# A change to a kernel

A Trainium2 kernel in raw Bass for eight cores. Each change is traced through the code before it is run; then its result is given, and at the end why.

## The inputs

From the reference program:

~~~python
kernel_name = 'mk_recurrent_d1_jaxref_1024_c9a68d'
def setup_inputs(seed: int = 0):
    np.random.seed(seed)
    _w = jnp.asarray
    def _L0_attn_setup():
        import jax, jax.numpy as jnp
        import numpy as np
        B, L, E, H, G, W, D = (2, 4096, 1024, 16, 2, 256, 64)
        def _rope(q, k, sin, cos):
            qe, qo = (q[..., ::2], q[..., 1::2])
            ke, ko = (k[..., ::2], k[..., 1::2])
            q_rot = jnp.concatenate([qe * cos - qo * sin, qe * sin + qo * cos], axis=-1)
            k_rot = jnp.concatenate([ke * cos - ko * sin, ke * sin + ko * cos], axis=-1)
            return (q_rot, k_rot)
        key = jax.random.key(seed)
        ks = jax.random.split(key, 8)
        kv_dim = E // (H // G)
        s = 0.02
        return {'x': jax.random.normal(ks[0], (B, L, E), jnp.float32), 'Wq1': jax.random.normal(ks[1], (E, E), jnp.float32) * s, 'Wq2': jax.random.normal(ks[2], (E, E), jnp.float32) * s, 'Wk1': jax.random.normal(ks[3], (E, kv_dim), jnp.float32) * s, 'Wk2': jax.random.normal(ks[4], (E, kv_dim), jnp.float32) * s, 'Wv': jax.random.normal(ks[5], (E, kv_dim), jnp.float32) * s, 'Wout': jax.random.normal(ks[6], (E, E), jnp.float32) * s, 'bout': jnp.zeros((E,), jnp.float32), 'lq1': jnp.full((D,), 0.1, jnp.float32), 'lk1': jnp.full((D,), 0.1, jnp.float32), 'lq2': jnp.full((D,), -0.1, jnp.float32), 'lk2': jnp.full((D,), -0.1, jnp.float32)}
    _L0_attn_in = _L0_attn_setup()
    def _L0_ffn_setup():
        import jax, jax.numpy as jnp
        import numpy as np
        DIM = 1024
        HIDDEN = 3072
        SCALE = 1.0 / 127.0
        def _dequant(w_int, dtype):
            return w_int.astype(dtype) * jnp.asarray(SCALE, dtype)
        key = jax.random.key(seed)
        k_x, k_g, k_u, k_d = jax.random.split(key, 4)
        x = jax.random.normal(k_x, (4, 2048, DIM), dtype=jnp.float32)
        w_gate = jax.random.randint(k_g, (HIDDEN, DIM), -127, 128, dtype=jnp.int32)
        w_up = jax.random.randint(k_u, (HIDDEN, DIM), -127, 128, dtype=jnp.int32)
        w_down = jax.random.randint(k_d, (DIM, HIDDEN), -127, 128, dtype=jnp.int32)
        return {'x': x, 'w_gate': w_gate, 'w_up': w_up, 'w_down': w_down}
    _L0_ffn_in = _L0_ffn_setup()
    _d = {
        "L0_attn_x": _L0_attn_in["x"],
        "L0_attn_Wq1": _L0_attn_in["Wq1"],
        "L0_attn_Wq2": _L0_attn_in["Wq2"],
        "L0_attn_Wk1": _L0_attn_in["Wk1"],
        "L0_attn_Wk2": _L0_attn_in["Wk2"],
        "L0_attn_Wv": _L0_attn_in["Wv"],
        "L0_attn_Wout": _L0_attn_in["Wout"],
        "L0_attn_bout": _L0_attn_in["bout"],
        "L0_attn_lq1": _L0_attn_in["lq1"],
        "L0_attn_lk1": _L0_attn_in["lk1"],
        "L0_attn_lq2": _L0_attn_in["lq2"],
        "L0_attn_lk2": _L0_attn_in["lk2"],
        "L0_ffn_w_gate": _L0_ffn_in["w_gate"],
        "L0_ffn_w_up": _L0_ffn_in["w_up"],
        "L0_ffn_w_down": _L0_ffn_in["w_down"],
    }
    _x0 = _d["L0_attn_x"]
    _d["L0_attn_x"] = jax.random.normal(jax.random.fold_in(jax.random.key(seed), 1), (2, 16384, 1024), dtype=_x0.dtype)
    del _x0
    return _d
~~~

## The kernel

This version passes the check below. Parts that the changes do not touch are left out, as marked.

~~~python
import numpy as np
from contextlib import ExitStack
import concourse.bass as bass
import concourse.mybir as mybir
from concourse.bass_utils import run_bass_kernel_spmd
F32 = mybir.dt.float32
BF16 = mybir.dt.bfloat16
I32 = mybir.dt.int32
AF = mybir.ActivationFunctionType
ALU = mybir.AluOpType
AX = mybir.AxisListType
B, L, E, H, G, W, D = 2, 16384, 1024, 16, 2, 256, 64
HID = 3072
NCORE = 8
QPC = 4096
NW = 16
AW = 2176
ACH = AW // 128
EPS = 1e-5
HALF127 = 0.5 / 127.0
CY = 0.25 / 127.0 ** 3
BLK = [(0, 512), (512, 512), (1024, 512), (1536, 512), (2048, 128)]
XSLOT = [0, 1, 2, 0, 1]
PBS = ([(0, j) for j in range(6)] + [(1, j) for j in range(6)]
# ... lines 25 to 27 left out
NPB = len(PBS)
PB_OF = {bj: i for i, bj in enumerate(PBS)}
V_AFTER = {14: 0, 17: 1, 26: 2, 35: 3, 37: 4}
T_BEFORE = {2: 4, 3: 5, 4: 6, 5: 7, 10: 8, 12: 9, 14: 10, 16: 11, 19: 12, 21: 13, 23: 14, 25: 15, 26: 16,
            28: 17, 30: 18, 32: 19, 34: 20, 36: 21, 38: 22, 40: 23, 42: 24}
T_OF = {ch: i for i, ch in T_BEFORE.items()}
ST_AFTER = {0: 5, 1: 6, 2: 7}
ST_AFTER.update({T_OF[ch] - 4: ch for ch in range(8, 25)})
TAB_AT = {3: 2, 16: 3, 19: 4}
CAST_AT = {34: 0, 37: 1, 40: 2, 43: 3}
WDC_AT = {12: 0, 17: 1, 22: 2, 27: 3, 32: 4}
WDC_BEAT = {40: 5, 52: 6, 64: 7}
WO_BEAT = 24
Q_AT = {22 + 2 * n: divmod(n, 4) for n in range(8)}
# ... lines 42 to 44 left out
    for ch in range(4):
# ... lines 46 to 55 left out
AUX, NAUX = _aux_numbers()
def _store_counts():
    tot, out = [0, 0, 0, 0], []
    for i, (b, j) in enumerate(PBS):
        tot[i % 4] += 16 * (8 if j == 8 else 1)
        out.append(tot[i % 4])
    return out, tot
EO_AFTER, EO_ALL = _store_counts()
def _x_slots():
    seen, slots, nth = [0, 0, 0, 0], [], []
    for ch in range(17 + 32):
        s = ch % 4 if ch < NP1 else (ch - NP1) % 2
        seen[s] += 1
        slots.append(s)
        nth.append(seen[s])
    return slots, nth
XS, XN = _x_slots()
BEATS = []
for _g in range(4):
    for _m in range(24):
        for _h in range(2):
            BEATS += [("G", _g, _m, _h), ("U", _g, _m, _h)]
    for _h in range(2):
        for _i in range(8):
            _m = _i if _h == 0 else 7 - _i
            BEATS += [("D0", _g, _m, _h), ("D1", _g, _m, _h), ("D2", _g, _m, _h), ("O", _g, _m, _h)]
NB = len(BEATS)
NU = 256
NQD = NU // 4
RL, RA, RT = 3, 6, 7
LV = lambda q: {14: 13, 15: 11, 31: 13}.get(q, 16)
def ub(u):
    if u < 64:
        return (15 * u) // 8
    return 121 + (49 * (u - u % 2 - 64)) // 20 + 2 * (u % 2)
U_AT = {}
for _u in range(NU):
    U_AT.setdefault(ub(_u), []).append(_u)
SCORES_AT = {}
for _u in range(NU):
    SCORES_AT.setdefault(ub(_u - 1) if _u >= 64 and _u % 2 else ub(_u), []).append(_u)
V_AT = {}
for _q in range(NQD):
    _b = ub(4 * _q + 3) + LV(_q)
    V_AT.setdefault(next((x for x in (_b, _b - 1, _b - 2) if x in SCORES_AT), _b), []).append(_q)
def _tenants():
    ffn, ring, by_beat, by_quad = 0, [], {}, {}
    for b in range(NB + 20):
        for q in V_AT.get(b, []):
            by_quad[q] = len(ring)
            ring.append(("a", q + 1))
        if b < NB and BEATS[b][0] in ("G", "U", "D0", "O"):
            by_beat[b] = (len(ring), ffn)
            ring.append(("d", ffn + 1))
            ffn += 1
    return ring, by_beat, by_quad, ffn
RING, RB, RQ, NFF = _tenants()
TH_OF, _n = {}, 0
# ... lines 114 to 117 left out
TH_B = sorted(TH_OF)
O_B = [b for b in range(NB) if BEATS[b][0] == "O"]
O_OF = {b: i for i, b in enumerate(O_B)}
GB = lambda i: 160 * (i // 24) + 4 * (i % 24)
CASTS = lambda i: i < 48
STORED = lambda i: 24 <= i < 48
def _gate_up_loads():
    slots = [(0, 1, 2, 5, 3, 4)[i % 6] if i < 18 else i % 3 for i in range(96)]
    nth = [sum(1 for j in range(i + 1) if slots[j] == s and CASTS(j) == CASTS(i)) for i, s in enumerate(slots)]
    prev = [max([j for j in range(i) if slots[j] == s], default=-1) for i, s in enumerate(slots)]
    return slots, nth, prev
WS, WN, WPREV = _gate_up_loads()
LATE_CAST = {}
# ... lines 131 to 134 left out
FFN_OF = lambda b: RB[b][1]
# ... lines 136 to 146 left out
        uses.append((s, sum(1 for x in loads if x[1] == s)))
    return loads, uses
WD_LOADS, WD_USES = _down_loads()
def _tables():
    inv = np.exp(np.arange(0, D, 2, dtype=np.float64) * (-np.log(10000.0) / D))
    freqs = np.concatenate([inv, inv, inv, inv])
    tabs = []
    for qq in range(4):
        ang = freqs[:, None] * (2048 * qq + np.arange(AW, dtype=np.float64))[None, :]
        s, c = np.sin(ang).astype(np.float32), np.cos(ang).astype(np.float32)
        tabs.append(np.ascontiguousarray(np.stack([s, c], axis=1)))
    return tabs
def build_nc():
    nc = bass.Bass("TRN2", target_bir_lowering=False, dynamic_dma_scratch_size=8192)
    ap = lambda name, shape, dt, kind: nc.dram_tensor(name, shape, dt, kind=kind).ap()
# ... lines 162 to 177 left out
    with ExitStack() as ctx:
        mksem = lambda n: ctx.enter_context(nc.semaphore(n))
        at = [(nc.sbuf_base + 31) // 32 * 32]
        def sb(name, shape, dt, over=None):
            size = int(np.prod(shape[1:])) * (2 if dt == BF16 else 4)
            off = at[0] if over is None else over
            if over is None:
                at[0] += (size + 31) // 32 * 32
            return nc.alloc_sbuf_tensor_at(name, shape, dt, offset=off)
        ident = sb("ident", [128, 128], BF16)
        zbias = sb("zbias", [128, 1], F32)
        ones1 = sb("ones1", [1, 128], F32)
        nhalf = sb("nhalf", [128, 1], F32)
        lamt = sb("lamt", [128, 8], F32)
        dots = sb("dots", [1, 130], F32)
        bo_sb = sb("bo_sb", [128, 16], F32)
        bnb = sb("bnb", [128, 2, 12], F32)
        mvb = sb("mvb", [128, 2, 2], F32)
        veps = sb("veps", [128, 2], F32)
        rstd = sb("rstd", [128, 49], F32)
        nmr = sb("nmr", [128, 49], F32)
        negm = sb("negm", [128, 4, 4], F32)
        zs = sb("zs", [128, 4, 4], F32)
        rz = sb("rz", [128, 4, 4], F32)
        o_h = at[0]
        h_sb = sb("h_sb", [128, 24, 1024], BF16)
        w_pair = [sb(f"w_pair{j}", [128, 8, 2, 128], BF16, over=o_h + 4096 * j) for j in range(9)]
        wv_sb = sb("wv_sb", [128, 8, 128], BF16, over=o_h + 4096 * 9)
        o_a = at[0]
        a_sb = [sb(f"a_sb{i}", [128, 8, 512], BF16) for i in range(3)]
        xna = [sb(f"xna{i}", [128, 8, 512], BF16, over=o_a + 8192 * i) for i in range(3)]
        xn_fm = sb("xn_fm", [128, 8, 1024], BF16)
# ... lines 210 to 214 left out
        wo_sb = sb("wo_sb", [128, 8, 8, 128], BF16)
        k_sb = sb("k_sb", [128, 2, AW], BF16)
        v_tm = sb("v_tm", [128, ACH, 128], BF16)
        q_sb = [sb(f"q_sb{i}", [128, 2, 8, 256], BF16) for i in range(2)]
        o_p = at[0]
        p_sb = [sb(f"p_sb{i}", [128, 2, 2, 256], BF16) for i in range(4)]
# ... lines 221 to 227 left out
        o_th = at[0]
        th = [sb(f"th{i}", [128, 512], F32) for i in range(2)]
        gg = [sb(f"gg{i}", [128, 512], F32) for i in range(2)]
        xrow += [sb(f"xrow{i + 2}", [128, E], F32, over=o_th + 4096 * i) for i in range(2)]
        hu = [sb(f"hu{i}", [128, 512], BF16) for i in range(2)]
        xr = [sb(f"xr{i}", [128, E], BF16) for i in range(2)]
        o_xt = at[0]
        xt = [sb(f"xt{i}", [128, 512], F32) for i in range(3)]
        lv_sb = sb("lv_sb", [1, 256], F32, over=o_xt)
        ps = [ctx.enter_context(nc.psum_tensor(f"ps{i}", [128, 2, 512], F32)) for i in range(4)]
        aux_bank = lambda n: ps[3][:, n % 2, :]
        ring_bank = lambda r: (ps[3], ps[3], ps[2], ps[2])[r % 4][:, r % 2, :]
        score_ps = lambda u: ps[u % 2][:].rearrange("p h (a k) -> p h a k", k=256)
        s_const = mksem("s_const")
        s_iden = mksem("s_iden")
        s_lv = mksem("s_lv")
        s_bo = mksem("s_bo")
        s_bs = mksem("s_bs")
        s_lm = mksem("s_lm")
        s_le = mksem("s_le")
        s_lc = mksem("s_lc")
        s_x = [mksem(f"s_x{i}") for i in range(4)]
# ... lines 250 to 271 left out
        s_wd = [mksem(f"s_wd{i}") for i in range(3)]
        s_xl = [mksem(f"s_xl{i}") for i in range(3)]
        s_so = [mksem(f"s_so{i}") for i in range(3)]
        s_ff = mksem("s_ff")
        s_th = mksem("s_th")
        s_dr = mksem("s_dr")
        s_ox = mksem("s_ox")
        s_s = mksem("s_s")
        s_mx = mksem("s_mx")
        s_p = mksem("s_p")
        s_rz = mksem("s_rz")
        s_pl = mksem("s_pl")
        s_A = mksem("s_A")
        s_T = [mksem(f"s_T{i}") for i in range(3)]
        s_av = mksem("s_av")
        s_ae = mksem("s_ae")
        rows_of = lambda ch: (x_attn[ch * 128:(ch + 1) * 128, :] if ch < ACH
                              else x_ffn[(ch - ACH) * 128:(ch - ACH + 1) * 128, :])
        unit = lambda u: (u // 16, (u // 8) % 2, u % 8)
        rows_beat = lambda ch: 160 * ((ch - NP1) // 8) + 90 + 7 * ((ch - NP1) % 8)
        ROWS_AT = {rows_beat(ch): ch for ch in range(NP1, 49)}
        def await_slot(e, i):
            if WPREV[i] >= 0:
                e.wait_ge(s_ff, FFN_OF(GB(WPREV[i]) + 3) + 1)
                await_store(e, WPREV[i])
        def await_tile(e, i):
            e.wait_ge((s_wc if CASTS(i) else s_w)[WS[i]], 16 * WN[i])
        def await_store(e, i):
            if STORED(i):
                e.wait_ge(s_gs[i % 8], 16 * ((i % 24) // 8 + 1))
        with nc.Block("all") as blk:
            @blk.sync
            def _(e):
                def load_rows(ch):
                    if 4 <= ch < 8:
                        e.wait_ge(s_no, ch - 3)
                    if ch >= NP1:
                        e.wait_ge(s_no, ch - 3 if ch == NP1 + 1 else ch - 1 if ch > NP1 + 1 else ch)
                    e.dma_start(out=xrow[XS[ch]][:], in_=rows_of(ch)).then_inc(s_x[XS[ch]], 16)
                def load_table(b):
                    tb, tn = BLK[b]
                    if b >= 3:
                        e.wait_ge(s_rv, PB_OF[b - 3, 8] + 1)
                    e.dma_start(out=tab_sb[b % 3][:, :, 0:tn],
                                in_=tab[:, :, tb:tb + tn]).then_inc(s_tab[b % 3], 16)
                def store_heads(i):
# ... lines 318 to 320 left out
                    if j < 8:
                        e.dma_start(out=scr_q[j, :, :, tb:tb + tn],
                                    in_=eo[i % 4][:, :, 0:tn]).then_inc(s_eo[i % 4], 16)
                        return
                    for a in range(4):
                        for o in range(2):
                            p0 = 64 * (a % 2) + 32 * o
                            e.dma_start(out=k_sb[p0:p0 + 32, a // 2, tb:tb + tn],
                                        in_=eo[i % 4][32 * a:32 * a + 32, o, 0:tn]).then_inc(s_eo[i % 4], 16)
                def load_q_part(pi, part):
                    h, o = divmod(part, 2)
                    n = 256 if pi < 8 else 128
                    rows = scr_q.rearrange("j (g h d) o t -> h o d (j g) t", g=2, h=2)[h, o]
                    e.dma_start(out=q_sb[pi % 2][32 * part:32 * part + 32, :, :, 0:n].rearrange("p a c t -> p (a c) t"),
                                in_=rows[:, :, 256 * pi:256 * pi + n]).then_inc(s_q[pi % 2], 16)
                def load_q(pi):
                    await_q(pi)
                    e.wait_ge(s_s, (4 * (pi - 2) + 2) * 8 + 8)
                    for part in range(4):
                        load_q_part(pi, part)
                def await_q(pi):
                    done = {}
                    for j in range(8):
                        i = PB_OF[pi // 2, j]
                        done[i % 4] = max(done.get(i % 4, 0), EO_AFTER[i])
                    for k in done:
                        e.wait_ge(s_eo[k], done[k])
                def load_gu(i):
                    await_slot(e, i)
                    await_store(e, i % 24 + 24)
                    e.dma_start(out=wgu[WS[i]][:], in_=scr_gu[i % 24]).then_inc(s_w[WS[i]], 16)
                def store_gu(i):
                    await_tile(e, i)
                    e.dma_start(out=scr_gu[i % 24], in_=wgu[WS[i]][:]).then_inc(s_gs[i % 8], 16)
                def load_wd(l):
                    m, s, after = WD_LOADS[l]
                    if l < 8:
                        e.wait_ge(s_cd[m], 16)
                    if l < 3:
                        tenant = max(i for i in range(18) if WS[i] == 3 + s)
                        e.wait_ge(s_ff, FFN_OF(GB(tenant) + 3) + 1)
                        await_store(e, tenant)
                    if after >= 0:
                        e.wait_ge(s_ff, FFN_OF(O_B[after]) + 1)
                    e.dma_start(out=wd_sb[s][:], in_=scr_wd[m]).then_inc(s_wd[s], 16)
                def transpose_rows(ch):
                    e.wait_ge(s_no, ch + 1)
                    c, g = (ch - ACH) % 8, (ch - ACH) // 8
                    e.wait_ge(s_ff, FFN_OF(160 * (g - 1) + 95) + 1)
                    e.dma_start_transpose(out=xn_fm[:, :, 128 * c:128 * c + 128],
                                          in_=xr[ch % 2][:]).then_inc(s_xt[ch % 2], 16)
                def transpose_pair(v):
                    qd = v // 2
                    if v == 0:
                        for s in range(4):
                            e.wait_ge(s_eo[s], EO_ALL[s])
                    if v % 2 == 0 and qd >= 2:
                        e.wait_ge(s_av, qd - 1)
                    e.wait_ge(s_A, 2 * v + 2)
                    e.dma_start_transpose(out=dT[qd % 2][:, 8 * (v % 2):8 * (v % 2) + 8, :],
                                          in_=d_sb[v % 3][:]).then_inc(s_T[v % 3], 16)
                def load_xt(o):
                    pz, m = o // 8, BEATS[O_B[o]][2]
                    if o >= 3:
                        e.wait_ge(s_so[o % 3], 16 * (o // 3))
                    e.dma_start(out=xt[o % 3][:], in_=x_res[pz, m]).then_inc(s_xl[o % 3], 16)
                def store_out(o):
                    pz, m = o // 8, BEATS[O_B[o]][2]
                    e.wait_ge(s_ox, o + 1)
                    e.dma_start(out=out[pz, m], in_=xt[o % 3][:]).then_inc(s_so[o % 3], 16)
# ... lines 391 to 406 left out
                for b in range(NB + 20):
                    for v in range(NU // 2):
                        if ub(2 * v + 1) + RT == b:
                            transpose_pair(v)
                    for i in range(24, 96):
                        if b == GB(WPREV[i]) + 4 and not CASTS(i):
                            load_gu(i)
                    for i in range(48):
                        if b == GB(i) + 1 and STORED(i):
                            store_gu(i)
                    for pi in range(2, 9):
                        if b == ub((4 * (pi - 2) + 2) * 8 + 7) + 2:
                            load_q(pi)
                    if b in ROWS_AT:
                        load_rows(ROWS_AT[b])
                    if b - 6 in ROWS_AT:
                        transpose_rows(ROWS_AT[b - 6])
                    while wd_next < len(WD_LOADS) and b >= (
                            76 + 4 * wd_next if WD_LOADS[wd_next][2] < 0 else O_B[WD_LOADS[wd_next][2]] + 1):
                        load_wd(wd_next)
                        wd_next += 1
                    for o in range(64):
                        if b == O_B[o] + 4:
                            store_out(o)
                        if b == (70 + 2 * o if o < 3 else O_B[o - 3] + 7):
                            load_xt(o)
                for s in range(3):
                    e.wait_ge(s_so[s], 16 * len(range(s, 64, 3)))
            @blk.gpsimd
            def _(e):
                def load_pair(j):
                    e.dma_start(out=w_pair[j][:].rearrange("p (r a) b c -> p r (a b c)", r=4),
                                in_=wqk[j].rearrange("p (r k) -> p r k", r=4),
                                max_dma_last_dim=2048).then_inc(s_wp[j], 16)
                def inverse_deviation(ch):
                    e.wait_ge(s_ve, ch + 1)
                    e.tensor_tensor(rstd[:, ch:ch + 1], veps[:, ch % 2:ch % 2 + 1], nhalf[:],
                                    ALU.pow).then_inc(s_pw, 1)
                    e.wait_ge(s_pw, ch + 1)
                    e.tensor_scalar(nmr[:, ch:ch + 1], mvb[:, ch % 2, 0:1], rstd[:, ch:ch + 1], -1.0,
                                    ALU.mult, ALU.mult).then_inc(s_nm, 1)
                def cast_gu(i):
                    await_slot(e, i)
                    if i == 3:
                        e.wait_ge(s_rv, PB_OF[2, 8] + 1)
                    if i in (4, 5):
                        e.wait_ge(s_rv, NPB)
                    e.dma_start(out=wgu[WS[i]][:].rearrange("p (r a) c -> p r (a c)", r=4),
                                in_=wgu_i[i % 24].rearrange("p (r k) -> p r k", r=4),
                                max_dma_last_dim=2048).then_inc(s_wc[WS[i]], 16)
                def convert_down(m):
                    e.dma_start(out=scr_wd[m].rearrange("p (a k) -> p a k", a=6),
                                in_=wd_i[m].rearrange("p (a k) -> p a k", a=6),
                                max_dma_last_dim=2048).then_inc(s_cd[m], 16)
                def rotate(i):
                    tn = BLK[PBS[i][0]][1]
                    e.wait_ge(s_rv, i + 1)
                    if i >= 4:
                        e.wait_ge(s_eo[i % 4], EO_AFTER[i - 4])
                    e.tensor_tensor(eo[i % 4][:, 0, 0:tn], r12[i % 2][:, 0, 0:tn], r12[i % 2][:, 1, 0:tn],
                                    ALU.subtract)
                    e.tensor_tensor(eo[i % 4][:, 1, 0:tn], r34[i % 2][:, 0, 0:tn], r34[i % 2][:, 1, 0:tn],
                                    ALU.add).then_inc(s_rq, 1)
                def scale_rows(u):
                    r = u % 4
                    e.wait_ge(s_rz, u + 1)
                    if u == 0:
                        e.wait_ge(s_lc, 4)
                    for h in range(2):
                        e.tensor_scalar(p_sb[r][:, h, 0, :], p_sb[r][:, h, 0, :], rz[:, r, 2 * h:2 * h + 1], CY,
                                        ALU.mult, ALU.mult)
                        ins = e.tensor_scalar(p_sb[r][:, h, 1, :], p_sb[r][:, h, 1, :],
                                              rz[:, r, 2 * h + 1:2 * h + 2], lamt[:, 1:2], ALU.mult, ALU.mult)
                        if h == 1:
                            ins.then_inc(s_pl, 1)
                def add_x(o):
                    e.wait_ge(s_dr, FFN_OF(O_B[o]) + 1)
                    e.wait_ge(s_xl[o % 3], 16 * (o // 3 + 1))
                    e.tensor_tensor(xt[o % 3][:], gg[o % 2][:], xt[o % 3][:], ALU.add).then_inc(s_ox, 1)
# ... lines 486 to 519 left out
            def _(e):
                def transposes(ch):
                    n = AUX["t", ch]
                    e.wait_ge(s_no, ch + 1)
                    if n >= 2:
                        e.wait_ge(s_ax, n - 1)
                    dst = aux_bank(n).bitcast(BF16)
                    for k in range(8):
                        ins = e.transpose(dst[:, k * 128:(k + 1) * 128], xr[ch % 2][:, k * 128:(k + 1) * 128],
                                          ident[:])
                        if k == 7:
                            ins.then_inc(s_au, 1)
                def project(i):
                    b, j = PBS[i]
# ... lines 534 to 538 left out
                    for o in range(2):
                        for k in range(8):
                            ins = e.matmul(ps[i % 3][:, o, 0:tn], w_pair[j][:, k, o, :],
                                           xna[XSLOT[b]][:, k, 0:tn], start=(k == 0), stop=(k == 7))
                            if o == 1 and k == 7:
                                ins.then_inc(s_pj, 1)
                def project_v(b):
                    n = AUX["v", b]
                    e.wait_ge(s_wv, 16)
                    e.wait_ge(s_ax, n - 1)
                    nc_ = BLK[b][1] // 128
                    for c in range(nc_):
                        for k in range(8):
                            ins = e.matmul(aux_bank(n)[:, c * 128:(c + 1) * 128],
                                           xna[XSLOT[b]][:, k, c * 128:(c + 1) * 128], wv_sb[:, k, :],
                                           start=(k == 0), stop=(k == 7))
                            if c == nc_ - 1 and k == 7:
                                ins.then_inc(s_au, 1)
                def take_bank(r):
                    if r < 2:
                        e.wait_ge(s_ax, NAUX)
                    elif r < 4:
                        e.wait_ge(s_rv, NPB)
                    else:
                        who, n = RING[r - 4]
                        if who == "a":
                            e.wait_ge(s_ae, n)
                        else:
                            e.wait_ge(s_dr, n)
                def scores(u):
                    n, qt, c = unit(u)
                    ch = n + qt
                    if u < 2:
                        e.wait_ge(s_rv, NPB - 2 + u)
                    else:
                        e.wait_ge(s_p, u - 1)
                    if u % 8 == 0:
                        e.wait_ge(s_q[(ch // 2) % 2], 64 * (ch // 4 + 1))
                        for b in range((n + 1) // 4 + 1):
                            i = PB_OF[b, 8]
                            e.wait_ge(s_eo[i % 4], EO_AFTER[i])
                    for p in range(2):
                        for h in range(2):
                            ins = e.matmul(score_ps(u)[:, h, p, :],
                                           q_sb[(ch // 2) % 2][64 * h:64 * h + 64, p, c,
                                                               128 * (ch % 2):128 * (ch % 2) + 128],
                                           k_sb[64 * h:64 * h + 64, p, 128 * n:128 * n + 256],
                                           start=(p == 0), stop=(p == 1))
                            if p == 1 and h == 1:
                                ins.then_inc(s_s, 1)
                def values(qd):
                    n = qd // 4
                    take_bank(RQ[qd])
                    for v in (2 * qd, 2 * qd + 1):
                        e.wait_ge(s_T[v % 3], 16 * (v // 3 + 1))
                    dst = ring_bank(RQ[qd])
                    src = dT[qd % 2][:].rearrange("p (u h k) q -> p u h k q", h=2, k=2)
                    for kb in range(2):
                        for h in range(2):
                            ins = e.matmul(dst[64 * h:64 * h + 64, :], v_tm[:, n + kb, 64 * h:64 * h + 64],
                                           src[:, :, h, kb, :], start=(kb == 0), stop=(kb == 1))
                            if kb == 1 and h == 1:
                                ins.then_inc(s_av, 1)
                def gate_up(b, up):
                    g, m, half = BEATS[b][1:]
                    i = 24 * g + m
                    take_bank(RB[b][0])
                    if half == 0 and not up:
                        await_tile(e, i)
                        if m == 0 and g == 0:
                            e.wait_ge(s_ax, AUX["t", NP1 - 1] + 1)
                        elif m == 0:
                            e.wait_ge(s_xt[0], 64 * g)
                            e.wait_ge(s_xt[1], 64 * g)
                    for k in range(8):
                        ins = e.matmul(ring_bank(RB[b][0]), wgu[WS[i]][:, 8 * up + k, :],
                                       xn_fm[:, k, 512 * half:512 * half + 512], start=(k == 0), stop=(k == 7))
                        if k == 7:
                            ins.then_inc(s_ff, 1)
                def down(b, part):
                    g, m, half = BEATS[b][1:]
                    b0 = b - part
                    o = O_OF[b0 + 3]
                    if part == 0:
                        take_bank(RB[b0][0])
                        e.wait_ge(s_wd[WD_USES[o][0]], 16 * WD_USES[o][1])
                        if o % 8 == 0:
                            e.wait_ge(s_dr, FFN_OF(160 * g + 4 * 15 + 2 * half + 1) + 1)
                    if part == 2 and o % 8 == 0:
                        e.wait_ge(s_dr, FFN_OF(160 * g + 4 * 23 + 2 * half + 1) + 1)
                    for k in range(8 * part, 8 * part + 8):
                        ins = e.matmul(ring_bank(RB[b0][0]), wd_sb[WD_USES[o][0]][:, k, :],
                                       h_sb[:, k, 512 * half:512 * half + 512], start=(k == 0), stop=(k == 23))
                        if k == 23:
                            ins.then_inc(s_ff, 1)
                def project_out(b):
                    g, m, half = BEATS[b][1:]
                    hh = 2 * g + half
                    take_bank(RB[b][0])
                    if O_OF[b] == 0:
                        e.wait_ge(s_wo, 16)
                    if O_OF[b] % 8 == 0:
                        e.wait_ge(s_ae, 8 * (hh + 1))
                    for c in range(8):
                        ins = e.matmul(ring_bank(RB[b][0]), wo_sb[:, m, c, :], a_sb[hh % 3][:, c, :],
                                       start=(c == 0), stop=(c == 7))
                        if c == 7:
                            ins.then_inc(s_ff, 1)
                e.wait_ge(s_lm, 2)
                e.matmul(aux_bank(0)[:, 0:2], ones1[:], dots[:, 128:130], start=True, stop=True).then_inc(s_au, 1)
                e.wait_ge(s_iden, 16)
                for ch in range(4):
# ... lines 651 to 657 left out
                for b in range(NB):
                    for u in SCORES_AT.get(b, []):
                        scores(u)
                    for q in V_AT.get(b, []):
# ... lines 662 to 672 left out
            def _(e):
                def statistics(ch):
                    par, buf = ch % 2, xrow[XS[ch]]
                    e.wait_ge(s_x[XS[ch]], 16 * XN[ch])
                    if ch >= 2:
                        e.wait_ge(s_nm, ch - 1)
                    e.bn_stats(bnb[:, par, 0:6], buf[:, 0:512])
                    e.bn_stats(bnb[:, par, 6:12], buf[:, 512:1024]).then_inc(s_st, 1)
                    e.wait_ge(s_st, ch + 1)
                    e.bn_aggr(mvb[:, par, :], bnb[:, par, :]).then_inc(s_mv, 1)
                    e.wait_ge(s_mv, ch + 1)
                    e.tensor_scalar(veps[:, par:par + 1], mvb[:, par, 1:2], EPS, None, ALU.add).then_inc(s_ve, 1)
                def rope(i):
# ... lines 686 to 690 left out
                    if i >= 2:
                        e.wait_ge(s_rq, i - 1)
                    src, tb = ps[i % 3][:, :, 0:tn], tab_sb[b % 3]
                    if j < 8:
                        e.tensor_tensor(r12[i % 2][:, :, 0:tn], src, tb[:, ::-1, 0:tn], ALU.mult)
                        e.tensor_tensor(r34[i % 2][:, :, 0:tn], src, tb[:, 0:2, 0:tn], ALU.mult).then_inc(s_rv, 1)
                    else:
                        e.scalar_tensor_tensor(r12[i % 2][:, :, 0:tn], src, 0.125, tb[:, ::-1, 0:tn],
                                               ALU.mult, ALU.mult)
                        e.scalar_tensor_tensor(r34[i % 2][:, :, 0:tn], src, 0.125, tb[:, 0:2, 0:tn],
                                               ALU.mult, ALU.mult).then_inc(s_rv, 1)
                def maxima(u):
                    e.wait_ge(s_s, u + 1)
                    e.tensor_reduce(negm[:, u % 4, :].rearrange("p (a b) -> p a b", b=2), score_ps(u),
                                    AX.X, ALU.max, negate=True).then_inc(s_mx, 1)
                def reciprocals(u):
                    e.wait_ge(s_p, u + 1)
                    e.reciprocal(rz[:, u % 4, :], zs[:, u % 4, :]).then_inc(s_rz, 1)
                def combine(u):
                    v = u // 2
                    e.wait_ge(s_pl, u + 1)
                    if v >= 3:
                        e.wait_ge(s_T[v % 3], 16 * (v // 3))
                    e.tensor_tensor(d_sb[v % 3][:, 512 * (u % 2):512 * (u % 2) + 512].rearrange("p (h k) -> p h k", h=2),
                                    p_sb[u % 4][:, :, 0, :], p_sb[u % 4][:, :, 1, :], ALU.add).then_inc(s_A, 1)
                def gate(b):
                    i = TH_OF[b]
                    e.wait_ge(s_th, i + 1)
                    e.scalar_tensor_tensor(hu[(b // 2) % 2][:], th[i % 2][:], 1.0, ring_bank(RB[b][0]),
                                           ALU.add, ALU.mult).then_inc(s_dr, 1)
                def up(b):
                    g, m, half = BEATS[b][1:]
                    e.wait_ge(s_ff, FFN_OF(b) + 1)
                    e.wait_ge(s_dr, FFN_OF(b))
                    e.tensor_tensor(h_sb[:, m, 512 * half:512 * half + 512], ring_bank(RB[b][0]),
                                    hu[((b - 1) // 2) % 2][:], ALU.mult).then_inc(s_dr, 1)
                def gate_down(b):
                    i, o = TH_OF[b], O_OF[b + 3]
                    e.wait_ge(s_th, i + 1)
                    if o == 0:
                        e.wait_ge(s_bs, 1)
                    if o >= 2:
                        e.wait_ge(s_ox, o - 1)
                    e.scalar_tensor_tensor(gg[o % 2][:], th[i % 2][:], 1.0, ring_bank(RB[b][0]),
                                           ALU.add, ALU.mult).then_inc(s_dr, 1)
                def gated(b):
                    m, o = BEATS[b][2], O_OF[b]
                    e.wait_ge(s_ff, FFN_OF(b) + 1)
                    e.wait_ge(s_dr, FFN_OF(b))
                    e.scalar_tensor_tensor(gg[o % 2][:], ring_bank(RB[b][0]), bo_sb[:, 8 + m:9 + m], gg[o % 2][:],
                                           ALU.add, ALU.mult).then_inc(s_dr, 1)
# ... lines 742 to 748 left out
                e.tensor_reduce(dots[:, 128:129], dots[:, 0:64], AX.X, ALU.add)
                e.tensor_reduce(dots[:, 129:130], dots[:, 64:128], AX.X, ALU.add).then_inc(s_lm, 1)
                for ch in range(4):
                    statistics(ch)
# ... lines 753 to 756 left out
                e.wait_ge(s_lc, 2)
                e.tensor_scalar(lamt[:, 6:7], lamt[:, 5:6], 0.1, 0.9, ALU.max, ALU.min).then_inc(s_lc, 1)
                e.wait_ge(s_lc, 3)
                e.tensor_scalar(lamt[:, 1:2], lamt[:, 6:7], -CY, None, ALU.mult).then_inc(s_lc, 1)
# ... lines 761 to 786 left out
            def _(e):
                def normalise(ch):
                    e.wait_ge(s_nm, ch + 1)
                    if 2 <= ch < NP1 + 2:
                        e.wait_ge(s_au, AUX["t", ch - 2] + 1)
                    elif ch >= NP1 + 2:
                        e.wait_ge(s_xt[ch % 2], 16 * ((ch - 2 - NP1) // 2 + 1))
                    e.activation(xr[ch % 2][:], xrow[XS[ch]][:], AF.Identity, bias=nmr[:, ch:ch + 1],
                                 scale=rstd[:, ch:ch + 1]).then_inc(s_no, 1)
                def load_rows(ch):
                    e.wait_ge(s_no, ch - 3)
                    e.dma_start(out=xrow[XS[ch]][:], in_=rows_of(ch)).then_inc(s_x[XS[ch]], 16)
                def evict_rows(ch):
# ... lines 800 to 810 left out
                    e.activation(dst, aux_bank(n).bitcast(BF16).rearrange("p (k t) -> p k t", k=8), AF.Identity,
                                 bias=zbias[:], scale=1.0).then_inc(s_ax, 1)
                def evict_v(b):
                    n, tn = AUX["v", b], BLK[b][1]
                    e.wait_ge(s_au, n + 1)
                    e.activation(v_tm[:, 4 * b:4 * b + tn // 128, :].rearrange("p a b -> p (a b)"),
                                 aux_bank(n)[:, 0:tn], AF.Identity, bias=zbias[:], scale=1.0).then_inc(s_ax, 1)
                def tanh(b):
                    i = TH_OF[b]
                    e.wait_ge(s_ff, FFN_OF(b) + 1)
                    if i >= 2:
                        e.wait_ge(s_dr, FFN_OF(TH_B[i - 2]) + 1)
                    e.activation(th[i % 2][:], ring_bank(RB[b][0]), AF.Tanh, bias=zbias[:],
                                 scale=HALF127 if BEATS[b][0] == "G" else CY).then_inc(s_th, 1)
                def exps(u, h):
                    if h == 0:
                        e.wait_ge(s_mx, u + 1)
                        if u == 0:
                            e.wait_ge(s_rq, NPB)
                        if u >= 4:
                            e.wait_ge(s_A, u - 3)
                    for p in range(2):
                        i = 2 * h + p
                        ins = e.activation(p_sb[u % 4][:, h, p, :], score_ps(u)[:, h, p, :], AF.Exp,
                                           bias=negm[:, u % 4, i:i + 1], scale=1.0,
                                           accum_out=zs[:, u % 4, i:i + 1])
                        if i == 3:
                            ins.then_inc(s_p, 1)
                def evict_a(qd):
                    t, ch = divmod(qd, 2)
                    n, qt = divmod(t, 2)
                    hh = n // 2
                    tok = 256 * (n % 2) + 128 * qt
                    e.wait_ge(s_av, qd + 1)
                    if hh >= 3 and qd % 8 == 0:
                        e.wait_ge(s_ff, FFN_OF(O_B[8 * (hh - 3) + 7]) + 1)
                    e.activation(a_sb[hh % 3][:, 4 * ch:4 * ch + 4, tok:tok + 128],
                                 ring_bank(RQ[qd]).rearrange("p (c q) -> p c q", c=4), AF.Identity,
                                 bias=zbias[:], scale=1.0).then_inc(s_ae, 1)
                e.dma_start(out=lv_sb[:], in_=lvec).then_inc(s_lv, 16)
                e.wait_ge(s_const, 1)
                e.wait_ge(s_au, 1)
                e.activation(lamt[:, 2:4], aux_bank(0)[:, 0:2], AF.Exp, bias=zbias[:], scale=1.0).then_inc(s_le, 1)
                e.wait_ge(s_le, 1)
                e.activation(lamt[:, 7:8], zbias[:], AF.Identity, bias=zbias[:], scale=1.0).then_inc(s_ax, 1)
                for ch in range(4):
                    normalise(ch)
# ... lines 858 to 866 left out
                    if i in V_AFTER:
                        evict_v(V_AFTER[i])
                for b in range(NB + 20):
                    if 1 <= b <= NB and BEATS[b - 1][0] == "G":
                        tanh(b - 1)
                    if 3 <= b <= NB + 2 and BEATS[b - 3][0] == "D0":
                        tanh(b - 3)
                    for u in U_AT.get(b, []):
                        exps(u, 0)
                        if u >= 64 and u % 2:
                            exps(u, 1)
                    for u in U_AT.get(b - 1, []):
                        if u < 64 or u % 2 == 0:
                            exps(u, 1)
                    for q in V_AT.get(b - 1, []):
                        evict_a(q)
                    if b - 4 in ROWS_AT:
                        normalise(ROWS_AT[b - 4])
    return nc
_BUILD_CACHE = {}
def _get_nc():
    if "nc" not in _BUILD_CACHE:
        _BUILD_CACHE["nc"] = build_nc()
    return _BUILD_CACHE["nc"]
def make_in_maps(x, wq1, wq2, wk1, wk2, wv, wout, bout, lvec, wg, wu, wd):
    c = np.ascontiguousarray
    tabs = _tables()
    heads = lambda w, n: w.reshape(8, 128, n, 32, 2)
    q1, q2, k1, k2 = heads(wq1, 16), heads(wq2, 16), heads(wk1, 2), heads(wk2, 2)
    pairs = [q[:, :, 4 * j:4 * j + 4] for q in (q1, q2) for j in range(4)]
    pairs.append(np.concatenate([k1, k2], axis=2))
    wqk = c(np.stack([t.transpose(1, 0, 4, 2, 3).reshape(128, 2048) for t in pairs]))
    wv_t = c(wv.reshape(8, 128, 128).transpose(1, 0, 2).reshape(128, 1024))
    wo_t = c(wout.reshape(8, 128, 8, 128).transpose(1, 2, 0, 3).reshape(128, 8192))
    tile = lambda w: w.reshape(24, 128, 8, 128).transpose(0, 3, 2, 1)
    wgu = c(np.concatenate([tile(wg), tile(wu)], axis=2).reshape(24, 128, 2048))
    wd_t = c(wd.reshape(8, 128, 24, 128).transpose(0, 3, 2, 1).reshape(8, 128, 3072))
# ... lines 904 to 906 left out
    for core in range(NCORE):
# ... lines 908 to 930 left out
    for core in range(NCORE):
# ... lines 932 to 936 left out
~~~

## The check

Each version is built for the chip and then run in the instruction-level simulator with its race detector on. The run must end, and the outputs must be finite and agree with the reference within bounds. A version can fail by a data race, a semaphore race, a deadlock, NaN or inf, wrong values, a read of memory that it has not written, or a refusal by the build. The simulator fills memory that was never written with NaN and refuses most reads of bytes that still belong to an earlier tile.

## Change 1, to the kernel above

~~~diff
--- before.py
+++ after.py
@@ -82,7 +82,20 @@
 NB = len(BEATS)
 NU = 256
 NQD = NU // 4
+def unit(u):
+    g, r = divmod(u, 64)
+    if MERGED(u):
+        return 4 * g + (r - 8) // 16 + r % 2, 1 - r % 2, ((r - 8) % 16) // 2
+    if g == 0:
+        return r // 16, (r // 8) % 2, r % 8
+    return 4 * g + 3 * (r // 56), r // 56, r % 8
+MERGED = lambda u: u >= 64 and 8 <= u % 64 < 56
+PAIRED = lambda u: u >= 64 or MERGED(u)
 RL, RA, RT = 3, 6, 7
+CM_OF = {u: 1 + sum(MERGED(x) for x in range(0, u, 2)) for u in range(0, NU, 2)}
+CHUNK = lambda u: unit(u)[0] + unit(u)[1]
+Q_LAST = {pi: max(u for u in range(NU) if CHUNK(u) // 2 == pi) for pi in range(9)}
+A_DONE = [1 + max(u // 4 for u in range(NU) if unit(u)[0] // 2 == hh) for hh in range(8)]
 LV = lambda q: {14: 13, 15: 11, 31: 13}.get(q, 16)
 def ub(u):
     if u < 64:
@@ -93,7 +106,7 @@
     U_AT.setdefault(ub(_u), []).append(_u)
 SCORES_AT = {}
 for _u in range(NU):
-    SCORES_AT.setdefault(ub(_u - 1) if _u >= 64 and _u % 2 else ub(_u), []).append(_u)
+    SCORES_AT.setdefault(ub(_u - 1) if PAIRED(_u) and _u % 2 else ub(_u), []).append(_u)
 V_AT = {}
 for _q in range(NQD):
     _b = ub(4 * _q + 3) + LV(_q)
@@ -197,6 +210,7 @@
         rstd = sb("rstd", [128, 49], F32)
         nmr = sb("nmr", [128, 49], F32)
         negm = sb("negm", [128, 4, 4], F32)
+        cmax = sb("cmax", [128, 2, 4, 3], F32)
         zs = sb("zs", [128, 4, 4], F32)
         rz = sb("rz", [128, 4, 4], F32)
         o_h = at[0]
@@ -234,10 +248,16 @@
         o_xt = at[0]
         xt = [sb(f"xt{i}", [128, 512], F32) for i in range(3)]
         lv_sb = sb("lv_sb", [1, 256], F32, over=o_xt)
-        ps = [ctx.enter_context(nc.psum_tensor(f"ps{i}", [128, 2, 512], F32)) for i in range(4)]
+        ps_all = ctx.enter_context(nc.psum_tensor("ps_all", [128, 8, 512], F32))
+        ps = [ps_all[:, 2 * i:2 * i + 2, :] for i in range(4)]
         aux_bank = lambda n: ps[3][:, n % 2, :]
         ring_bank = lambda r: (ps[3], ps[3], ps[2], ps[2])[r % 4][:, r % 2, :]
-        score_ps = lambda u: ps[u % 2][:].rearrange("p h (a k) -> p h a k", k=256)
+        merged_ps = lambda p, h: ps_all[:, 2 * p + h, 0:384]
+        def score_ps(u):
+            if MERGED(u):
+                k0 = 128 * (u % 2)
+                return ps_all[:, 0:4, k0:k0 + 256].rearrange("q (a h) k -> q h a k", h=2)
+            return ps[u % 2].rearrange("p h (a k) -> p h a k", k=256)
         s_const = mksem("s_const")
         s_iden = mksem("s_iden")
         s_lv = mksem("s_lv")
@@ -278,6 +298,7 @@
         s_ox = mksem("s_ox")
         s_s = mksem("s_s")
         s_mx = mksem("s_mx")
+        s_cm = mksem("s_cm")
         s_p = mksem("s_p")
         s_rz = mksem("s_rz")
         s_pl = mksem("s_pl")
@@ -287,7 +308,6 @@
         s_ae = mksem("s_ae")
         rows_of = lambda ch: (x_attn[ch * 128:(ch + 1) * 128, :] if ch < ACH
                               else x_ffn[(ch - ACH) * 128:(ch - ACH + 1) * 128, :])
-        unit = lambda u: (u // 16, (u // 8) % 2, u % 8)
         rows_beat = lambda ch: 160 * ((ch - NP1) // 8) + 90 + 7 * ((ch - NP1) % 8)
         ROWS_AT = {rows_beat(ch): ch for ch in range(NP1, 49)}
         def await_slot(e, i):
@@ -335,7 +355,7 @@
                                 in_=rows[:, :, 256 * pi:256 * pi + n]).then_inc(s_q[pi % 2], 16)
                 def load_q(pi):
                     await_q(pi)
-                    e.wait_ge(s_s, (4 * (pi - 2) + 2) * 8 + 8)
+                    e.wait_ge(s_s, Q_LAST[pi - 2] + 1)
                     for part in range(4):
                         load_q_part(pi, part)
                 def await_q(pi):
@@ -415,7 +435,7 @@
                         if b == GB(i) + 1 and STORED(i):
                             store_gu(i)
                     for pi in range(2, 9):
-                        if b == ub((4 * (pi - 2) + 2) * 8 + 7) + 2:
+                        if b == ub(Q_LAST[pi - 2]) + 2:
                             load_q(pi)
                     if b in ROWS_AT:
                         load_rows(ROWS_AT[b])
@@ -568,31 +588,49 @@
                 def scores(u):
                     n, qt, c = unit(u)
                     ch = n + qt
+                    if MERGED(u) and u % 2:
+                        return
                     if u < 2:
                         e.wait_ge(s_rv, NPB - 2 + u)
+                    elif MERGED(u) or MERGED(u - 2):
+                        e.wait_ge(s_p, u - u % 2)
                     else:
                         e.wait_ge(s_p, u - 1)
                     if u % 8 == 0:
                         e.wait_ge(s_q[(ch // 2) % 2], 64 * (ch // 4 + 1))
-                        for b in range((n + 1) // 4 + 1):
+                        for b in range(min(ch + 1, ACH - 1) // 4 + 1):
                             i = PB_OF[b, 8]
                             e.wait_ge(s_eo[i % 4], EO_AFTER[i])
                     for p in range(2):
                         for h in range(2):
-                            ins = e.matmul(score_ps(u)[:, h, p, :],
-                                           q_sb[(ch // 2) % 2][64 * h:64 * h + 64, p, c,
-                                                               128 * (ch % 2):128 * (ch % 2) + 128],
-                                           k_sb[64 * h:64 * h + 64, p, 128 * n:128 * n + 256],
-                                           start=(p == 0), stop=(p == 1))
+                            qs = q_sb[(ch // 2) % 2][64 * h:64 * h + 64, p, c, 128 * (ch % 2):128 * (ch % 2) + 128]
+                            if MERGED(u):
+                                ins = e.matmul(merged_ps(p, h), qs, k_sb[64 * h:64 * h + 64, p, 128 * n:128 * n + 384],
+                                               start=True, stop=True)
+                            else:
+                                ins = e.matmul(score_ps(u)[:, h, p, :], qs,
+                                               k_sb[64 * h:64 * h + 64, p, 128 * n:128 * n + 256],
+                                               start=(p == 0), stop=(p == 1))
                             if p == 1 and h == 1:
-                                ins.then_inc(s_s, 1)
+                                ins.then_inc(s_s, 2 if MERGED(u) else 1)
                 def values(qd):
-                    n = qd // 4
+                    n = unit(4 * qd)[0]
                     take_bank(RQ[qd])
                     for v in (2 * qd, 2 * qd + 1):
                         e.wait_ge(s_T[v % 3], 16 * (v // 3 + 1))
                     dst = ring_bank(RQ[qd])
                     src = dT[qd % 2][:].rearrange("p (u h k) q -> p u h k q", h=2, k=2)
+                    if MERGED(4 * qd):
+                        for w in range(2):
+                            for kb in range(2):
+                                for h in range(2):
+                                    ins = e.matmul(dst[64 * h:64 * h + 64, 256 * w:256 * w + 256],
+                                                   v_tm[:, n + w + kb, 64 * h:64 * h + 64],
+                                                   src[:, w::2, h, kb, :],
+                                                   start=(w == 0 and kb == 0), stop=(w == 1 and kb == 1))
+                                    if w == 1 and kb == 1 and h == 1:
+                                        ins.then_inc(s_av, 1)
+                        return
                     for kb in range(2):
                         for h in range(2):
                             ins = e.matmul(dst[64 * h:64 * h + 64, :], v_tm[:, n + kb, 64 * h:64 * h + 64],
@@ -638,7 +676,7 @@
                     if O_OF[b] == 0:
                         e.wait_ge(s_wo, 16)
                     if O_OF[b] % 8 == 0:
-                        e.wait_ge(s_ae, 8 * (hh + 1))
+                        e.wait_ge(s_ae, A_DONE[hh])
                     for c in range(8):
                         ins = e.matmul(ring_bank(RB[b][0]), wo_sb[:, m, c, :], a_sb[hh % 3][:, c, :],
                                        start=(c == 0), stop=(c == 7))
@@ -700,9 +738,22 @@
                         e.scalar_tensor_tensor(r34[i % 2][:, :, 0:tn], src, 0.125, tb[:, 0:2, 0:tn],
                                                ALU.mult, ALU.mult).then_inc(s_rv, 1)
                 def maxima(u):
+                    if MERGED(u):
+                        if u % 2 == 0:
+                            maxima_merged(u)
+                        return
                     e.wait_ge(s_s, u + 1)
                     e.tensor_reduce(negm[:, u % 4, :].rearrange("p (a b) -> p a b", b=2), score_ps(u),
                                     AX.X, ALU.max, negate=True).then_inc(s_mx, 1)
+                def maxima_merged(u):
+                    i = u // 2
+                    e.wait_ge(s_s, u + 2)
+                    e.tensor_reduce(cmax[:, i % 2].rearrange("q (h a) k -> q h a k", a=2),
+                                    ps_all[:, 0:4, 0:384].rearrange("q (a h) (k c) -> q h a k c", h=2, c=128),
+                                    AX.X, ALU.max, negate=True).then_inc(s_cm, 1)
+                    e.wait_ge(s_cm, CM_OF[u])
+                    e.tensor_tensor(negm[:, u % 4:u % 4 + 2, :], cmax[:, i % 2, :, 0:2].rearrange("q i w -> q w i"),
+                                    cmax[:, i % 2, :, 1:3].rearrange("q i w -> q w i"), ALU.min).then_inc(s_mx, 2)
                 def reciprocals(u):
                     e.wait_ge(s_p, u + 1)
                     e.reciprocal(rz[:, u % 4, :], zs[:, u % 4, :]).then_inc(s_rz, 1)
@@ -837,15 +888,26 @@
                         if i == 3:
                             ins.then_inc(s_p, 1)
                 def evict_a(qd):
-                    t, ch = divmod(qd, 2)
-                    n, qt = divmod(t, 2)
-                    hh = n // 2
-                    tok = 256 * (n % 2) + 128 * qt
+                    n, qt, c = unit(4 * qd)
+                    hh, tok = n // 2, 256 * (n % 2) + 128 * qt
                     e.wait_ge(s_av, qd + 1)
-                    if hh >= 3 and qd % 8 == 0:
-                        e.wait_ge(s_ff, FFN_OF(O_B[8 * (hh - 3) + 7]) + 1)
-                    e.activation(a_sb[hh % 3][:, 4 * ch:4 * ch + 4, tok:tok + 128],
-                                 ring_bank(RQ[qd]).rearrange("p (c q) -> p c q", c=4), AF.Identity,
+                    if MERGED(4 * qd) and n % 2 == 1 and hh >= 2 and c == 0:
+                        e.wait_ge(s_ff, FFN_OF(O_B[8 * (hh - 2) + 7]) + 1)
+                    if not MERGED(4 * qd):
+                        if hh >= 3 and n % 2 == 0 and qt == 0 and c == 0:
+                            e.wait_ge(s_ff, FFN_OF(O_B[8 * (hh - 3) + 7]) + 1)
+                        e.activation(a_sb[hh % 3][:, c:c + 4, tok:tok + 128],
+                                     ring_bank(RQ[qd]).rearrange("p (c q) -> p c q", c=4), AF.Identity,
+                                     bias=zbias[:], scale=1.0).then_inc(s_ae, 1)
+                        return
+                    src = ring_bank(RQ[qd]).rearrange("p (w c q) -> p w c q", w=2, c=2)
+                    if n % 2 == 0:
+                        e.activation(a_sb[hh % 3][:, c:c + 2, 128:384].rearrange("p c (w q) -> p w c q", w=2),
+                                     src, AF.Identity, bias=zbias[:], scale=1.0).then_inc(s_ae, 1)
+                        return
+                    e.activation(a_sb[hh % 3][:, c:c + 2, 384:512], src[:, 0], AF.Identity,
+                                 bias=zbias[:], scale=1.0)
+                    e.activation(a_sb[(hh + 1) % 3][:, c:c + 2, 0:128], src[:, 1], AF.Identity,
                                  bias=zbias[:], scale=1.0).then_inc(s_ae, 1)
                 e.dma_start(out=lv_sb[:], in_=lvec).then_inc(s_lv, 16)
                 e.wait_ge(s_const, 1)
@@ -873,10 +935,10 @@
                         tanh(b - 3)
                     for u in U_AT.get(b, []):
                         exps(u, 0)
-                        if u >= 64 and u % 2:
+                        if PAIRED(u) and u % 2:
                             exps(u, 1)
                     for u in U_AT.get(b - 1, []):
-                        if u < 64 or u % 2 == 0:
+                        if not PAIRED(u) or u % 2 == 0:
                             exps(u, 1)
                     for q in V_AT.get(b - 1, []):
                         evict_a(q)
~~~

### Trace

1. Hunks in order.
- `unit`, `MERGED`, `PAIRED`, `CM_OF`, `CHUNK`, `Q_LAST`, `A_DONE` become module names; units from 64 on get a new order.
- `SCORES_AT` uses `PAIRED`.
- New SBUF tensor `cmax` [128,2,4,3] F32, 96 bytes.
- PSUM becomes one `ps_all` of 8 banks; `ps[i]` are views; `merged_ps` and `score_ps` address banks 0-3.
- New semaphore `s_cm`.
- `load_q` waits and beats use `Q_LAST`.
- `scores` writes 384 columns for a merged pair and raises `s_s` by 2; waits on `s_p` and `s_eo` change.
- `values` has a merged branch; `project_out` waits for `A_DONE`.
- `maxima_merged` writes `cmax`, then two slots of `negm`.
- `evict_a` gets new destinations and `a_sb` guards; the exps loop uses `PAIRED`.

2. Unit map. For u=64..71, n=4, qt=0, c=0..7. u=72 (r=8): n=4, qt=1, c=0; u=73: n=5, qt=0, c=0; both have chunk 5. u=86/87: c=7. u=88/89: n=5 qt=1 and n=6 qt=0, chunk 6. u=104/105: n=6/7, chunk 7. u=120..127: n=7, qt=1, chunk 8. Each (n, qt, c) appears once per group of 64. The last, u=248..255, is n=15, qt=1, chunk 16. `PAIRED` equals `u >= 64`, so the `SCORES_AT` and exps schedules are unchanged.

3. PSUM layout. `merged_ps(p, h)` is bank 2p+h, columns 0:384. `score_ps(u)` with `"q (a h) k -> q h a k"` gives bank 2a+h, so `[:, h, p, :]` is the same bank. k0 is 0 for the even unit (chunks n, n+1) and 128 for the odd one (n+1, n+2). Each output stays in one bank, and the two row tiles h=0 and h=1 use different banks. The key slice ends at most at 128*14+384 = 2176 = AW. The ring stays in banks 4-7. The eight banks equal the earlier four two-bank tensors.

4. Could PE overwrite scores still being read? Merged: `e.wait_ge(s_p, u - u % 2)`, so scores(72) needs 72, which means exps(71) done. scores(74) needs exps(73). Leaving the stretch: u=120 and 121 satisfy `MERGED(u - 2)` and wait for 120; u=122 waits for 121, when exps(120), the last reader of banks 0-1, is done. DVE's reads precede `s_mx`, which exps await before `s_p`. No overlap on banks 0-3 is left.

5. Does the stricter wait deadlock? ub(u)-ub(u-2) is 4 or 5 for even u, and exps(u-1) sits on ACT at ub(u-2)+2, so at beat ub(u)-2 or earlier. ACT there issues `tanh(b - 1)` and `evict_a` of beat b-1, which need earlier PE beats. For u=74: ub(72)=140, ub(73)=142, ub(74)=145. exps(73) also needs `s_A` >= 70, combine(69), about ten beats older by unit order. The vector loop is left out; whether it calls `maxima` by `U_AT` or `SCORES_AT`, the even call at or near ub(u) raises `s_mx` by 2 and the odd call returns. The printed lines show no cycle.

6. `s_s` and q loads. `Q_LAST` is 23, 55, 87, 119, 151, 183, 215 for pi=0..6, exactly the old `(4*pi+2)*8+7`. After scores(86) `s_s` is 88 = `Q_LAST[2] + 1`. Every chunk change (u=72, 88, 104, 120) is at u%8==0, where `s_q` is awaited; ch=8 at u=120 needs slot 0 at 64*3, the load of pi=4 issued near beat 178, while ub(120)=258. Correct.

7. Key wait. Merged reads chunks ch-1..ch+1; `min(ch + 1, ACH - 1) // 4 + 1` covers block (ch+1)//4. For ch=16 that is blocks 0..4. Early units wait for a later block sooner, for example u=40 (n=2, qt=1) waits for block 1; those stores are for projections that precede the beats, since scores(0) already needs `s_rv` of NPB-2. `rotate(i+4)` waits for EO_AFTER[i] before its eo slot is refilled, so the count cannot be met by later stores. `store_heads` is partly left out. Nothing breaks in what is printed.

8. `maxima_merged`. The reduce input is q, h, a, k, c: partition plus four free dims, 2x2x3x128. The Trainium skill describes an operand as a 4-D element pattern with the partition count carried separately, so the pattern can be encoded; which limit the builder sets for this op the skill does not say. Output index is 2h+a, matching `i = 2 * h + p`. Then `cmax[..., 0:2]` and `[..., 1:3]` with `min` give -max(chunk w, chunk w+1), the right row maximum for window w. `negm` slots u%4 and u%4+1 are 0,1 or 2,3. Both inputs are SBUF at partition 0.

9. Is `cmax` read before it is written? The DVE drain does not make read-after-write safe by the Trainium skill, and here `e.wait_ge(s_cm, CM_OF[u])` supplies the wait: CM_OF[72]=1, CM_OF[74]=2, CM_OF[118]=24, CM_OF[136]=25. The `negm` rewrite at u follows scores(u), which followed exps(u-1), so old readers (u-4, u-3) are finished. `s_mx` rises by 2 to u+2, and exps(u) and exps(u+1) are satisfied. The general guideline that compute semaphores step by 1 is a doubt about `then_inc(s_s, 2)` and `then_inc(s_mx, 2)`; one instruction per pair carries each increment, the last of the pair's four matmuls and the `tensor_tensor` that writes both `negm` slots, so no premature wake-up exists.

10. `values`, quad of u=72..75: units c0 w0, c0 w1, c1 w0, c1 w1. `src[:, w::2, h, kb, :]` is 2x128 columns, into `dst[..., 256*w:...]`, with `v_tm` chunk n+w+kb, at most 16. Is it wrong that w=1 never has start? The start matmul at w=0, kb=0 clears the whole bank's written bits in the quadrants of half h; w=1, kb=0 therefore overwrites, and w=1, kb=1 adds. That is the one-first_mm idiom with disjoint columns in the Trainium skill. h=0 and h=1 write different quadrants, each with its own start. Closed by the flags.

11. `evict_a`. unit(4*qd) gives c=0,2,4,6 in merged quads. Columns are (w, c, q). For n even: tokens 128:256 for w=0, 256:384 for w=1, right. For n odd: w=0 to `a_sb[hh % 3]` 384:512, w=1 to `a_sb[(hh + 1) % 3]` 0:128, right. u=120..127: tok = 256+128 = 384. The first of the two activations carries no semaphore; ACT is strict FIFO, and the second's increment follows it.

12. `a_sb` reuse. The first write of odd hh+1 is the quad at r=24, c=0, guarded by `O_B[8 * (hh - 2) + 7]`, the last reader of hh+1-3. For u=88: hh=2, O_B[7] is beat 127, and the evict comes at about beat 203. Even hh from 4 on is guarded at r=0 as before; u=128 waits for beat 159. No wait looks forward.

13. `A_DONE`: hh=0: 8, hh=1: 16, hh=2: u=102 gives 26, hh=3: 32. For hh=2 the first O beat is 259, while values(25) is issued at ub(103)+16 = 232. hh=3: 287 against 291. hh=4: 388 against 419. hh=5: 447 against 451. hh=7: 604 against 611. All values precede their consumer on PE, and all writes of hh=2, including u=100..103, are counted.

14. Views and names: the printed slices of `ps[i]` in `rope`, `project` and `aux_bank` have the same shapes; `unit` is now global. SBUF grows by 96 bytes; the total cannot be formed from the printed lines.

15. Weighing. No fault survives. The riskiest access is the four-bank write of `scores`, closed by `e.wait_ge(s_p, u - u % 2)`. The residual doubts are the five-dim reduce operand and the steps of 2, possible refusals with no printed line against them. The forecast is a pass.

Verdict before the run: it passes the check (chance of passing: 86 in 100).

### Result

The version passed the check. It also gave the right result on a Trainium2 chip.

## Why change 1 passed

A near version failed with a data race:

~~~text
PsumBankConflict: PSUM bank conflict (core 0): Activation READ(ps_all) and the earlier DVE READ(ps_all) both use PSUM bank 0, partitions 0-31, and nothing orders them: the earlier instruction is DVE instruction #565 and engine Activation is only synchronized with DVE instructions through #561.
Prior Instruction I-13264 : DVE TensorReduce out=[dt.float32@negm_55_set+4:[[16, 128], [1, 4]]] in=[dt.float32@ps_all_set+128:[[4096, 128], [512, 2], [1024, 2], [1, 256]]] op=AluOpType.max axis=AxisListType.X negate=True  update:S[s_mx]++1
[cut]
~~~

From that version to this one (the hunks that bear on the fault; 2 others are left out):

~~~diff
--- before.py
+++ after.py
@@ -212,4 +211,5 @@
         nmr = sb("nmr", [128, 49], F32)
         negm = sb("negm", [128, 4, 4], F32)
+        cmax = sb("cmax", [128, 2, 4, 3], F32)
         zs = sb("zs", [128, 4, 4], F32)
         rz = sb("rz", [128, 4, 4], F32)
@@ -299,4 +299,5 @@
         s_s = mksem("s_s")
         s_mx = mksem("s_mx")
+        s_cm = mksem("s_cm")
         s_p = mksem("s_p")
         s_rz = mksem("s_rz")
@@ -738,7 +739,20 @@
                                                ALU.mult, ALU.mult).then_inc(s_rv, 1)
                 def maxima(u):
+                    if MERGED(u):
+                        if u % 2 == 0:
+                            maxima_merged(u)
+                        return
                     e.wait_ge(s_s, u + 1)
                     e.tensor_reduce(negm[:, u % 4, :].rearrange("p (a b) -> p a b", b=2), score_ps(u),
                                     AX.X, ALU.max, negate=True).then_inc(s_mx, 1)
+                def maxima_merged(u):
+                    i = u // 2
+                    e.wait_ge(s_s, u + 2)
+                    e.tensor_reduce(cmax[:, i % 2].rearrange("q (h a) k -> q h a k", a=2),
+                                    ps_all[:, 0:4, 0:384].rearrange("q (a h) (k c) -> q h a k c", h=2, c=128),
+                                    AX.X, ALU.max, negate=True).then_inc(s_cm, 1)
+                    e.wait_ge(s_cm, CM_OF[u])
+                    e.tensor_tensor(negm[:, u % 4:u % 4 + 2, :], cmax[:, i % 2, :, 0:2].rearrange("q i w -> q w i"),
+                                    cmax[:, i % 2, :, 1:3].rearrange("q i w -> q w i"), ALU.min).then_inc(s_mx, 2)
                 def reciprocals(u):
                     e.wait_ge(s_p, u + 1)
~~~

The weakest place is a merged pair sharing banks 0-3: windows 0:256 and 128:384 of one score row. The Trainium skill's PSUM page says two engines may not touch one bank and quadrant at once, reads against reads included.

In the near version every unit ran its own reduce over `score_ps(u)` with one `s_mx` increment. The prior instruction there reads `ps_all_set+128` across four banks and writes `negm_55_set+4`, slot 1, so it is an odd merged unit's reduce. The printed part of the message does not show the Activation instruction, but of the printed ones only `exps` reads banks 0-3. The odd unit's own `exps` waits for the increment that this reduce carries, and earlier units' `exps` end before the pair's scores are written. That leaves the even partner's `exps`, which waits only for `s_mx` at its own `u + 1`, one count before the odd reduce. Banks 0-3 are common to both, so bank 0 conflicts, as reported.

Here `maxima` returns for the odd unit, and `maxima_merged` reads `ps_all[:, 0:4, 0:384]` once. Its `s_cm` increment, `e.wait_ge(s_cm, CM_OF[u])`, and the `tensor_tensor` over `cmax`, which is in SBUF, come before `then_inc(s_mx, 2)`. For units 72 and 73 `s_mx` goes from 72 to 74, so `exps(72)`, waiting for 73, starts after DVE's last read of those banks. `e.wait_ge(s_p, u - u % 2)` holds the next PE write until both units' exps end.

The trace in hindsight. The forecast was right. Steps 4 and 9 decided it: DVE's reads precede `s_mx`, which rises by 2 only after the reduce and the `min`. Step 4, though, asked only about PE overwriting scores; the DVE-against-Activation read conflict between the two units of a pair was never posed as a question, and step 15 named the PE write as riskiest.

The result settles the five-dim reduce operand of step 8, the increments of 2 of step 9 and the SBUF room left open in step 14. Step 5 leaned on the left-out vector loop, step 7 partly on `store_heads`.

To carry over. When two work units come to share PSUM banks, check that one engine's last read for both units precedes the semaphore that releases another engine's read for the first, or that waits order that other read before the one engine's read for the second, even where nobody writes.
